# A change to a kernel

A Trainium2 kernel in Tile for eight cores. Each change is traced through the code before it is run; then its result is given, and at the end why.

## The inputs

From the reference program:

~~~python
kernel_name = 'mk_conv_attn_hybrid_d2_conv_nhwc1024_r4_ac42e3'
~~~

The reference program's inputs, by name, type and shape, before any split over the cores:

~~~text
x: bfloat16 [16, 16, 16, 256]
L0_conv_t: bfloat16 [16]
L0_conv_weights1: bfloat16 [16, 16, 16, 2]
L0_conv_ke_weights: bfloat16 [4, 8, 32]
L0_conv_ke_bias: bfloat16 [1, 1, 32]
L1_attn_W_q: bfloat16 [256, 256]
L1_attn_W_k: bfloat16 [256, 256]
L1_attn_W_v: bfloat16 [256, 256]
L1_attn_W_o: bfloat16 [256, 256]
L1_ffn_router_w: bfloat16 [256, 8]
L1_ffn_w_fc: bfloat16 [8, 256, 1024]
L1_ffn_w_proj: bfloat16 [8, 1024, 256]
~~~

## The kernel

This version passes the check below.

~~~python
import math
import ml_dtypes
import numpy as np
import concourse.bass as bass
import concourse.tile as tile
from concourse import mybir
from concourse.replica_groups import (
    PhysicalAddress,
    get_dma_mask_from_physical,
    logical_to_physical_core_id,
)
W = 96
FILL = {0: 3392, 8: 3776, 17: 2688, 37: 1856, 141: 864, 186: 2112, 191: 1344, 200: 896, 214: 160, 225: 896, 230: 608, 231: 96, 233: 896, 234: 4128, 236: 1300, 240: 1100}
F32 = mybir.dt.float32
BF16 = mybir.dt.bfloat16
ALU = mybir.AluOpType
AF = mybir.ActivationFunctionType
AX = mybir.AxisListType
NEG = -1.0e30
class _WarmPE:
    def __init__(self, nc):
        self.nc, self.n, self.zero, self.spare = nc, 0, None, None
    def fill(self):
        cols = FILL.get(self.n, 0) if self.spare is not None else 0
        while cols > 0:
            c = min(cols, 128)
            self.nc.tensor.matmul(self.spare[:, 0:c], self.zero[:, 0:128], self.zero[:, 0:c], start=True, stop=True)
            cols -= c
        self.n += 1
    def matmul(self, *args, **kw):
        self.fill()
        return self.nc.tensor.matmul(*args, **kw)
    def transpose(self, *args, **kw):
        self.fill()
        return self.nc.tensor.transpose(*args, **kw)
def input_shard_spec():
    return {"x": (("core_a", "core_b", "hbm"), None, None, None)}
def _consts():
    P = 128
    l = np.arange(256)
    m = np.arange(16)
    ang = 2 * np.pi * np.outer(l, m) / 256.0
    F = np.concatenate([np.cos(ang), -np.sin(ang)], axis=1)
    sc = np.where(m == 0, 1.0, 2.0) / 256.0
    Gr = (np.cos(ang) * sc).T
    Gi = (-np.sin(ang) * sc).T
    Gi[0] = 0.0
    G = np.concatenate([Gr, Gi], axis=0)
    q = np.arange(P)
    cmask = np.concatenate([np.zeros((P, P)), np.where(q[None, :] <= q[:, None], 0.0, NEG)], axis=1)
    tri = (q[:, None] < q[None, :]).astype(np.float64)
    Fp = F.reshape(2, P, 32).transpose(1, 0, 2).reshape(P, 64)
    Gz = np.zeros((P, 4, 256))
    for g in range(4):
        Gz[32 * g:32 * g + 32, g] = G
    GT = np.tile(G.reshape(32, 2, P).transpose(2, 1, 0), (1, 1, 4)).reshape(P, 256)
    gb = (q[:, None] // 32 == np.arange(4)[None, :])
    Gz = Gz.reshape(P, 1024)
    io = np.tile(np.arange(1, W + 1)[None, :], (P, 1))
    ca = np.concatenate([np.eye(P), Fp], axis=1).astype(ml_dtypes.bfloat16)
    cb = np.concatenate([Gz, cmask, tri, np.ones((P, P)), GT, io], axis=1).astype(ml_dtypes.bfloat16)
    gm = (q[:, None] // 8 == q[None, :] // 8) / 8.0
    half = 16
    fr = np.exp(np.float32(-math.log(10000.0)) * np.arange(half, dtype=np.float32) / np.float32(half)).astype(np.float32)
    ct = np.zeros((32, 3))
    ct[:, 0] = np.concatenate([fr, fr])
    ct[:, 1] = np.concatenate([np.zeros(16), np.full(16, 0.25)])
    ct[:, 2] = np.concatenate([np.zeros(16), np.full(16, np.pi / 2)])
    em = np.zeros((P, 16))
    k = np.arange(32)
    em[:32] = (k[:, None] // 8 == np.arange(16)[None, :] % 4)
    tm = ((q[:, None] // 16) % 4 == np.arange(4)[None, :])
    e8 = np.tile(np.arange(8)[None, :], (P, 1))
    cf = np.concatenate([gm, em, tm, e8, gb], axis=1).astype(np.float32)
    return ca, cb, cf, ct.astype(np.float32)
def kernel(tc, ins, outs):
    nc = tc.nc
    P = 128
    can, cbn, cfn, ctn = _consts()
    ca_d = nc.inline_tensor(can, name="cst_a")
    cb_d = nc.inline_tensor(cbn, name="cst_b")
    cf_d = nc.inline_tensor(cfn, name="cst_f")
    ct_d = nc.inline_tensor(ctn, name="cst_t")
    out = outs[0]
    PE = mybir.EngineType.PE
    from contextlib import ExitStack, nullcontext
    with ExitStack() as st:
        cp = st.enter_context(tc.sbuf_pool(name="cp", bufs=1))
        wp = st.enter_context(tc.sbuf_pool(name="wp", bufs=1))
        sp = st.enter_context(tc.sbuf_pool(name="sp", bufs=2))
        s3 = st.enter_context(tc.sbuf_pool(name="s3", bufs=3))
        ps = st.enter_context(tc.psum_pool(name="ps", bufs=2))
        pz = st.enter_context(tc.psum_pool(name="pz", bufs=1))
        pe = _WarmPE(nc)
        def psum(tag, shape, dt, name):
            return (ps if tag in "abh" else pz).tile(shape, dt, name=name, tag=tag)
        x = []
        xv = ins["x"].rearrange("b t i c -> (b t i) c").rearrange("(n p) c -> p n c", p=P)
        def load(eng, shape, dt, src, name, pool=cp):
            t = pool.tile(shape, dt, name=name)
            eng.dma_start(out=t[:], in_=src)
            return t
        xa = load(nc.sync, [P, 2, 2, 256], BF16, xv.rearrange("p (b n) c -> p b n c", b=2), "xa")
        x = [xa[:, 0], xa[:, 1]]
        ca = load(nc.sync, [P, can.shape[1]], BF16, ca_d[:, :], "ca")
        tb = load(nc.sync, [32, 16], BF16, ins["L0_conv_t"][:].partition_broadcast(32), "tb")
        ct = load(nc.sync, [32, 3], F32, ct_d[:, :], "ct")
        w8 = cp.tile([P, 16, 16, 2], BF16, name="w8")
        nc.sync.dma_start(out=w8[:].rearrange("p o x r -> p (o x r)"),
                          in_=ins["L0_conv_weights1"].rearrange("i o x r -> i (o x r)").partition_broadcast(8))
        cf = load(nc.sync, [P, cfn.shape[1]], F32, cf_d[:, :], "cf")
        keb = load(nc.sync, [32, 32], BF16, ins["L0_conv_ke_weights"].rearrange("h c m -> (h c) m"), "keb")
        kbb = load(nc.sync, [P, 32], BF16,
                   ins["L0_conv_ke_bias"].rearrange("a b m -> (a b m)").partition_broadcast(P), "kbb")
        Wqk = {}
        for nm in ("o", "q", "k", "v"):
            Wqk[nm] = load(nc.gpsimd, [P, 2, 256], BF16, ins["L1_attn_W_" + nm].rearrange("(k p) d -> p k d", p=P), "W" + nm)
        Rb = load(nc.sync, [P, 2, 8], BF16, ins["L1_ffn_router_w"].rearrange("(k p) e -> p k e", p=P), "Rb")
        cb = load(nc.sync, [P, cbn.shape[1]], BF16, cb_d[:, :], "cb")
        wfa = wp.tile([P, 8, 2, 1024], BF16, name="wfa")
        wpa = wp.tile([P, 8, 8, 256], BF16, name="wpa")
        for e in range(8):
            nc.sync.dma_start(out=wfa[:, e], in_=ins["L1_ffn_w_fc"][e].rearrange("(k p) f -> p k f", p=P))
            nc.sync.dma_start(out=wpa[:, e], in_=ins["L1_ffn_w_proj"][e].rearrange("(k p) d -> p k d", p=P))
        wfc = [wfa[:, e] for e in range(8)]
        wpj = [wpa[:, e] for e in range(8)]
        ident = ca[:, 0:128]
        Fm = ca[:, 128:192].rearrange("p (k m) -> p k m", k=2)
        Gz = cb[:, 0:1024].rearrange("p (g l) -> p g l", g=4)
        cmask = cb[:, 1024:1280]
        tri = cb[:, 1280:1408]
        ones = cb[:, 1408:1536]
        GT = cb[:, 1536:1792].rearrange("p (k m) -> p k m", k=2)
        iota1 = cb[:, 1792:1792 + W]
        gm = cf[:, 0:128]
        em = cf[0:32, 128:144]
        tm = cf[:, 144:148]
        e8 = cf[:, 148:156]
        gb = cf[:, 156:160]
        freq, ph4, phs = ct[:, 0:1], ct[:, 1:2], ct[:, 2:3]
        wz = cp.tile([P, 256], BF16, name="wz")
        mh = cp.tile([P, 4], F32, name="mh")
        E = cp.tile([32, 16], F32, name="E")
        wt = cp.tile([P, 2, 16, 2], F32, name="wt")
        WBD = cp.tile([P, 32, 4, 16], BF16, name="WBD")
        WBA = cp.tile([P, 16, 4, 16], BF16, name="WBA")
        ab8 = cp.tile([P, 16, 16], BF16, name="ab8")
        awb = cp.tile([P, 2, 16], BF16, name="awb")
        rn = cp.tile([P, 16, 2], F32, name="rn")
        def timestep():
            v = nc.vector
            a_ = cp.tile([32, 16], F32, name="a_")
            u_ = cp.tile([32, 16], F32, name="u_")
            r_ = cp.tile([32, 16], F32, name="r_")
            v.tensor_scalar(a_[:], tb[:], freq, None, ALU.mult)
            yield
            v.tensor_scalar(u_[:], a_[:], 1.0 / (2 * math.pi), ph4, ALU.mult, ALU.add)
            yield
            MAGIC = 12582912.0
            v.tensor_scalar(u_[:], u_[:], MAGIC, None, ALU.add)
            yield
            v.tensor_scalar(u_[:], u_[:], MAGIC, None, ALU.subtract)
            yield
            C1 = 6.28125
            C2 = float(np.float32(np.round((2 * math.pi - C1) * 2**21) / 2**21))
            C3 = 2 * math.pi - C1 - C2
            src = a_
            for c in (C1, C2, C3):
                v.scalar_tensor_tensor(r_[:], u_[:], -c, src[:], ALU.mult, ALU.add)
                src = r_
                yield
            v.tensor_scalar(r_[:], r_[:], phs, 3.1415925, ALU.add, ALU.min)
            yield
            v.tensor_scalar(r_[:], r_[:], -3.1415925, None, ALU.max)
            nc.scalar.activation(E[:], r_[:], AF.Sin)
        kef = cp.tile([32, 32], F32, name="kef")
        def conv_weights():
            Em = cp.tile([32, 16, 16], F32, name="Em")
            nc.vector.tensor_tensor(Em[:], E[:].unsqueeze(2).to_broadcast([32, 16, 16]),
                                    em.unsqueeze(1).to_broadcast([32, 16, 16]), ALU.mult)
            pt = psum("h", [P, 2, 32], F32, "pt")
            for h in range(2):
                pe.matmul(pt[:, h, :], Em[:].rearrange("k t i -> k (t i)")[:, h * 128:(h + 1) * 128], kef[:],
                                 start=True, stop=True)
            return pt
        def conv_weights2(pt):
            nc.vector.tensor_tensor(wt[:].rearrange("p h x r -> p h (x r)"), pt[:],
                                    kbb[:].unsqueeze(1).to_broadcast([P, 2, 32]), ALU.add)
        w8r = w8[:].rearrange("p o x r -> p (x r) o")
        def expand(t):
            if t == 1:
                nc.scalar.activation(WBD[:, :, t, :], w8r, AF.Copy, scale=tm[:, t:t + 1])
            else:
                nc.vector.tensor_scalar(WBD[:, :, t, :], w8r, tm[:, t:t + 1], None, ALU.mult)
        a8 = cp.tile([P, 16, 16], F32, name="a8")
        sq8 = cp.tile([P, 16, 16, 2], F32, name="sq8")
        def abs_weights():
            nc.scalar.activation(sq8[:], w8[:], AF.Square)
        def abs_weights2():
            nc.gpsimd.tensor_tensor(a8[:], sq8[:, :, :, 0], sq8[:, :, :, 1], ALU.add)
        def expand_abs():
            for t in range(4):
                nc.vector.tensor_scalar(WBA[:, :, t, :], ab8[:], tm[:, t:t + 1], None, ALU.mult)
        def conv_norm():
            sq = cp.tile([P, 2, 16, 2], F32, name="sq")
            nc.vector.tensor_tensor(sq[:], wt[:], wt[:], ALU.mult)
            aw = cp.tile([P, 2, 16], F32, name="aw")
            nc.vector.tensor_tensor(aw[:], sq[:, :, :, 0], sq[:, :, :, 1], ALU.add)
            nc.scalar.activation(awb[:], aw[:], AF.Sqrt)
            nc.scalar.preload_act_table(AF.Exp)
        def conv_norm2():
            pn = psum("h", [P, 16, 2], F32, "pn")
            for xx in range(16):
                for g in range(2):
                    r = slice(64 * g, 64 * g + 64)
                    pe.matmul(pn[r, xx, :], WBA[r, xx].rearrange("p t o -> p (t o)"), awb[r, :, xx],
                                     start=True, stop=True)
            nc.vector.tensor_scalar(rn[:], pn[:], 1e-12, 1.0, ALU.add, ALU.max)
            nc.vector.reciprocal(rn[:], rn[:])
        WoT = cp.tile([P, 2, 256], BF16, name="WoT")
        A = cp.tile([P, 2, 256], BF16, name="A")
        B = cp.tile([P, 2, 264], BF16, name="B")
        Rc = cp.tile([P, 2, 8], F32, name="Rc")
        Rhl = cp.tile([P, 2, 16], BF16, name="Rhl")
        GRhl = cp.tile([P, 4, 16], BF16, name="GRhl")
        Rf = cp.tile([P, 2, 8], F32, name="Rf")
        def router_a():
            pR = psum("h", [P, 8], F32, "pR")
            for k in range(2):
                pe.matmul(pR[:], ones, Rb[:, k, :], start=(k == 0), stop=(k == 1))
            return pR
        def router_b(pR):
            for k in range(2):
                nc.vector.scalar_tensor_tensor(Rc[:, k, :], pR[:], -1.0 / 256, Rf[:, k, :], ALU.mult, ALU.add)
            nc.vector.tensor_copy(Rhl[:, :, 0:8], Rc[:])
            nc.vector.tensor_tensor(Rhl[:, :, 8:16], Rc[:], Rhl[:, :, 0:8], ALU.subtract)
        def router_c():
            pGR = psum("h", [P, 8], F32, "pGR")
            i = 0
            for h in range(2):
                for k in range(2):
                    pe.matmul(pGR[:], GT[:, k, :], Rhl[:, k, 8 * h:8 * h + 8], start=(i == 0), stop=(i == 3))
                    i += 1
            pWR = psum("b", [P, 2, 16], F32, "pWR")
            for ek in range(2):
                for dk in range(2):
                    pe.matmul(pWR[:, ek, :], Wqk["o"][:, dk, ek * 128:(ek + 1) * 128], Rhl[:, dk, :],
                                     start=(dk == 0), stop=(dk == 1))
            return pGR, pWR
        WR = cp.tile([P, 2, 8], F32, name="WR")
        GR = cp.tile([P, 4, 8], F32, name="GR")
        wrh = cp.tile([P, 2, 8], F32, name="wrh")
        WRhl = cp.tile([P, 2, 2, 8], BF16, name="WRhl")
        def router_d(pGR, pWR):
            nc.vector.tensor_copy(wrh[:], pWR[:, :, 0:8])
            gbb = gb.unsqueeze(2).to_broadcast([P, 4, 8])
            nc.vector.tensor_tensor(GR[:], pGR[:].unsqueeze(1).to_broadcast([P, 4, 8]), gbb, ALU.mult)
            nc.vector.tensor_tensor(WR[:], pWR[:, :, 8:16], wrh[:], ALU.add)
            nc.vector.tensor_copy(GRhl[:, :, 0:8], GR[:])
            nc.vector.tensor_tensor(GRhl[:, :, 8:16], GR[:], GRhl[:, :, 0:8], ALU.subtract)
            nc.vector.tensor_copy(WRhl[:, 0], WR[:])
            nc.vector.tensor_tensor(WRhl[:, 1], WR[:], WRhl[:, 0], ALU.subtract)
        def router_e():
            pBR = psum("h", [P, 2, 8], F32, "pBR")
            for dk in range(2):
                i = 0
                for h in range(2):
                    for ek in range(2):
                        pe.matmul(pBR[:, dk, :], Wqk["v"][:, ek, dk * 128:(dk + 1) * 128], WRhl[:, h, ek, :],
                                         start=(i == 0), stop=(i == 3))
                        i += 1
            nc.vector.tensor_copy(B[:, :, 256:264], pBR[:])
        def weight_products0():
            pw = psum("h", [P, 2, 256], BF16, "pw")
            for ek in range(2):
                for dk in range(2):
                    pe.transpose(pw[:, dk, ek * 128:(ek + 1) * 128], Wqk["o"][:, ek, dk * 128:(dk + 1) * 128], ident)
            nc.scalar.copy(WoT[:], pw[:])
        def weight_products1():
            pA = psum("h", [P, 2, 256], F32, "pA")
            for dk in range(2):
                for ek in range(2):
                    pe.matmul(pA[:, dk, :], Wqk["q"][:, ek, dk * 128:(dk + 1) * 128], Wqk["k"][:, ek, :],
                                     start=(ek == 0), stop=(ek == 1))
            nc.scalar.activation(A[:], pA[:], AF.Copy, scale=1.0 / 16)
        def weight_products2():
            pB = psum("h", [P, 2, 256], F32, "pB")
            for dk in range(2):
                for ek in range(2):
                    pe.matmul(pB[:, dk, :], Wqk["v"][:, ek, dk * 128:(dk + 1) * 128], WoT[:, ek, :],
                                     start=(ek == 0), stop=(ek == 1))
            nc.scalar.copy(B[:, :, 0:256], pB[:])
        xT = cp.tile([P, 2, 2, 256], BF16, name="xT")
        def conv_px():
            pxs = []
            for b in range(2):
                px = psum("ab"[b], [P, 2, 256], BF16, "px")
                for k in range(2):
                    for n in range(2):
                        pe.transpose(px[:, k, n * 128:(n + 1) * 128], x[b][:, n, k * 128:(k + 1) * 128], ident)
                pxs.append(px)
            return pxs
        def conv_front(pxs, fill):
            gst = cp.tile([P, 2, 2, 2], F32, name="gst")
            bs = cp.tile([P, 2, 2, 6], F32, name="bs")
            for b in range(2):
                for k in range(2):
                    nc.vector.bn_stats(bs[:, b, k, :], pxs[b][:, k, :])
                nc.scalar.copy(xT[:, b], pxs[b][:])
            for b in range(2):
                for k in range(2):
                    nc.vector.bn_aggr(gst[:, b, k, :], bs[:, b, k, :])
                    fill()
            gs4 = gst[:].rearrange("p b k s -> p (b k) s")
            g2 = cp.tile([P, 4], F32, name="g2")
            nc.vector.tensor_tensor(g2[:], gs4[:, :, 0], gs4[:, :, 0], ALU.mult)
            fill()
            nc.vector.tensor_tensor(gs4[:, :, 1], gs4[:, :, 1], g2[:], ALU.add)
            for _ in range(5):
                fill()
            return gs4
        def conv_pg(gs4):
            pg = psum("g", [P, 4, 2], F32, "pg")
            pe.matmul(pg[:].rearrange("p a b -> p (a b)"), gm, gs4.rearrange("p a b -> p (a b)"),
                             start=True, stop=True)
            return pg
        def conv_front2(pg, fill):
            gs = cp.tile([P, 4, 2], F32, name="gs")
            nc.vector.tensor_copy(gs[:], pg[:])
            gv = cp.tile([P, 4], F32, name="gv")
            nc.vector.tensor_tensor(gv[:], gs[:, :, 0], gs[:, :, 0], ALU.mult)
            nc.vector.scalar_tensor_tensor(gv[:], gs[:, :, 1], 1e-5, gv[:], ALU.add, ALU.subtract)
            grs = cp.tile([P, 4], F32, name="grs")
            nc.gpsimd.tensor_tensor(grs[:], gv[:], mh[:], ALU.pow)
            nm = cp.tile([P, 2, 4], BF16, name="nm")
            nc.vector.tensor_scalar(nm[:, 0, :], gs[:, :, 0], -1.0, None, ALU.mult)
            nc.vector.scalar_tensor_tensor(nm[:, 1, :], gs[:, :, 0], -1.0, nm[:, 0, :], ALU.mult, ALU.subtract)
            fill()
            Fs = cp.tile([P, 2, 2, 32], BF16, name="Fs")
            for b in range(2):
                nc.vector.tensor_tensor(Fs[:, b], Fm, grs[:, 2 * b:2 * b + 2].unsqueeze(2).to_broadcast([P, 2, 32]),
                                        ALU.mult)
            return nm, Fs
        def conv_mid(nm, Fs):
            pf = psum("g", [P, 2, 2, 2, 16], F32, "pf")
            for b in range(2):
                first = True
                for j in range(2):
                    for k in range(2):
                        pe.matmul(pf[:, b].rearrange("p n r x -> p n (r x)"),
                                         nm[:, j, 2 * b + k:2 * b + k + 1].to_broadcast([P, P]),
                                         Fs[:, b, k, :].unsqueeze(1).to_broadcast([P, 2, 32]),
                                         start=(first and b == 0), stop=False, skip_group_check=True)
                        first = False
                for n in range(2):
                    for k in range(2):
                        pe.matmul(pf[:, b, n].rearrange("p r x -> p (r x)"), xT[:, b, k, n * 128:(n + 1) * 128],
                                         Fs[:, b, k, :], start=False, stop=(k == 1), skip_group_check=True)
            return pf
        Z = cp.tile([P, 16, 3, 2, 2], BF16, name="Z")
        def conv_mid2(pf):
            t1 = cp.tile([P, 2, 2, 2, 16], F32, name="t1")
            t2 = cp.tile([P, 2, 2, 2, 16], F32, name="t2")
            wre = wt[:, :, :, 0].unsqueeze(2).to_broadcast([P, 2, 2, 16])
            wim = wt[:, :, :, 1].unsqueeze(2).to_broadcast([P, 2, 2, 16])
            for b in range(2):
                nc.vector.tensor_tensor(t1[:, b], pf[:, b], wre, ALU.mult)
                nc.vector.tensor_tensor(t2[:, b], pf[:, b], wim, ALU.mult)
            zv = Z[:].rearrange("p x c b h -> p c b h x")
            nc.vector.tensor_tensor(zv[:, 1], t1[:, :, :, 0, :], t2[:, :, :, 1, :], ALU.subtract)
            nc.vector.tensor_tensor(zv[:, 2], t1[:, :, :, 1, :], t2[:, :, :, 0, :], ALU.add)
            nc.vector.scalar_tensor_tensor(zv[:, 0], t1[:, :, :, 1, :], -1.0, t2[:, :, :, 0, :], ALU.mult, ALU.subtract)
        def conv_mix(po):
            for xx in range(16):
                for ri in range(2):
                    for g in range(2):
                        r = slice(64 * g, 64 * g + 64)
                        pe.matmul(po[r, xx], WBD[r, 2 * xx + ri].rearrange("p t o -> p (t o)"),
                                         Z[r, xx, 1 - ri:3 - ri].rearrange("p c b h -> p (c b h)"),
                                         start=(ri == 0), stop=(ri == 1))
        def conv_back(po):
            OF = cp.tile([P, 2, 2, 2, 16], BF16, name="OF")
            pov = po[:].rearrange("p x (r b h) -> p b h r x", r=2, b=2)
            rnb = rn[:].rearrange("p x h -> p h x").unsqueeze(2).to_broadcast([P, 2, 2, 16])
            for b in range(2):
                nc.vector.tensor_tensor(OF[:, b], pov[:, b], rnb, ALU.mult)
            yield
            pot = psum("g", [P, P], BF16, "pot")
            pe.transpose(pot[:], OF[:].rearrange("p b h r x -> p (b h r x)"), ident)
            OFT = cp.tile([P, P], BF16, name="OFT")
            nc.vector.tensor_copy(OFT[:], pot[:])
            pc = {}
            for b in range(2):
                pc[b] = [psum("ab"[b], [P, 256], F32, "pc") for n in range(2)]
                for n in range(2):
                    pe.matmul(pc[b][n][:], ident, x[b][:, n, :], start=True, stop=False)
            yield
            for b in range(2):
                for n in range(2):
                    pe.matmul(pc[b][n][:], OFT[:], Gz[:, 2 * b + n, :], start=False, stop=True)
            yield pc, OFT
        def token_logits(OFT):
            tl = psum("g", [P, 4, 8], F32, "tlp")
            for g in range(4):
                b, n = divmod(g, 2)
                for k in range(2):
                    for h in range(2):
                        pe.matmul(tl[:, g, :], xT[:, b, k, n * 128:(n + 1) * 128], Rhl[:, k, 8 * h:8 * h + 8],
                                         start=(k == 0 and h == 0), stop=False)
                for h in range(2):
                    pe.matmul(tl[:, g, :], OFT[:], GRhl[:, g, 8 * h:8 * h + 8], start=False, stop=(h == 1))
            t = cp.tile([P, 2, 2, 8], F32, name="tl")
            nc.scalar.copy(t[:].rearrange("p b n e -> p (b n) e"), tl[:])
            return t
        def ln_stats(src, rs_out, nm):
            mv = cp.tile([P, 2, 2], F32, name="mv" + nm)
            bs = sp.tile([P, 2, 6], F32, name="bs2")
            for n in range(2):
                nc.vector.bn_stats(bs[:, n, :], src[n])
            for n in range(2):
                nc.vector.bn_aggr(mv[:, n, :], bs[:, n, :])
            ve = cp.tile([P, 2], F32, name="ve" + nm)
            nc.vector.tensor_scalar(ve[:], mv[:, :, 1], 1e-5, None, ALU.add)
            nc.gpsimd.tensor_tensor(rs_out[:], ve[:], mh[:, 0:2], ALU.pow)
            return mv
        def ln_apply(src, dst, mv, rs, nm, late=False):
            if late:
                for n in range(2):
                    nc.gpsimd.tensor_scalar(dst[:, n, :], src[n], mv[:, n, 0:1], rs[:, n:n + 1], ALU.subtract, ALU.mult)
                return
            nmr = cp.tile([P, 1], F32, name="nmr" + nm)
            nc.vector.scalar_tensor_tensor(nmr[:], mv[:, 1, 0:1], -1.0, rs[:, 1:2], ALU.mult, ALU.mult)
            nc.vector.tensor_scalar(dst[:, 0, :], src[0], mv[:, 0, 0:1], rs[:, 0:1], ALU.subtract, ALU.mult)
            nc.scalar.activation(dst[:, 1, :], src[1], AF.Identity, bias=nmr[:], scale=rs[:, 1:2])
        T2s, lgs, Ms = {}, {}, {}
        def mask(b, pS):
            if b:
                both = psum("g", [P, 384], F32, "pS")
            for qt in (1, 0):
                kv = 128 * (qt + 1)
                pS[qt] = both[:, 256 - 256 * qt:384 - 128 * qt] if b else psum("h", [P, 256], F32, "pS")
                pe.matmul(pS[qt][:, :kv], ident, cmask[:, 256 - kv:256], start=(b == 0 or qt == 1), stop=False,
                          skip_group_check=True)
        def attn_stage(b, pc, tl):
            tg = "ab"[b]
            xn = cp.tile([P, 2, 256], BF16, name=f"xn{b}")
            rs1 = cp.tile([P, 2], F32, name=f"rs1{b}")
            src = [t[:] for t in pc]
            mv = ln_stats(src, rs1, f"1{b}")
            yield
            ln_apply(src, xn, mv, rs1, f"1{b}")
            T1 = cp.tile([P, 2, 256], F32, name=f"T1{b}")
            for n in range(2):
                nc.scalar.copy(T1[:, n, :], pc[n][:])
            xnT = cp.tile([P, 2, 256], BF16, name=f"xnT{b}")
            yield
            pxt = psum("hg"[b], [P, 2, 256], BF16, "pxt")
            for n in range(2):
                if n:
                    yield
                for k in range(2):
                    pe.transpose(pxt[:, k, n * 128:(n + 1) * 128], xn[:, n, k * 128:(k + 1) * 128], ident)
            nc.vector.tensor_copy(xnT[:], pxt[:])
            pS, V = {}, cp.tile([P, 2, 264], BF16, name=f"V{b}")
            mask(b, pS)
            yield
            uT = cp.tile([P, 2, 256], BF16, name=f"uT{b}")
            pu = [psum(tg, [P, 256], F32, "pu") for _ in range(2)]
            for dk in range(2):
                for k in range(2):
                    pe.matmul(pu[dk][:], A[:, k, dk * 128:(dk + 1) * 128], xnT[:, k, :],
                                     start=(k == 0), stop=(k == 1))
            nc.scalar.copy(uT[:, 0, :], pu[0][:])
            nc.scalar.copy(uT[:, 1, :], pu[1][:])
            yield
            def values(n):
                pv = psum(tg, [P, 264], F32, "pv")
                for k in range(2):
                    pe.matmul(pv[:], xnT[:, k, n * 128:(n + 1) * 128], B[:, k, :],
                                     start=(k == 0), stop=(k == 1))
                nc.scalar.copy(V[:, n, :], pv[:])
            values(0)
            for qt in (1, 0):
                kv = 128 * (qt + 1)
                for k in range(2):
                    pe.matmul(pS[qt][:, :kv], uT[:, k, qt * 128:(qt + 1) * 128],
                                     xnT[:, k, :kv], start=False, stop=(k == 1), skip_group_check=True)
            values(1)
            yield
            T2 = cp.tile([P, 2, 256], F32, name=f"T2{b}")
            lg = cp.tile([P, 2, 8], F32, name=f"lg{b}")
            nmx, pr, sm, rsm, prT, pO = {}, {}, {}, {}, {}, {}
            for qt in (1, 0):
                kv = 128 * (qt + 1)
                nmx[qt] = sp.tile([P, 1], F32, name="nmx")
                nc.vector.tensor_reduce(nmx[qt][:], pS[qt][:, :kv], AX.X, ALU.max, negate=True)
                pr[qt] = sp.tile([P, 256], BF16, name="pr")
                sm[qt] = sp.tile([P, 1], F32, name="sm")
                exps[b] = nc.scalar.activation(pr[qt][:, :kv], pS[qt][:, :kv], AF.Exp, bias=nmx[qt][:],
                                               accum_out=sm[qt][:])
            yield
            for qt in (1, 0):
                kv = 128 * (qt + 1)
                rsm[qt] = sp.tile([P, 1], F32, name="rsm")
                nc.vector.reciprocal(rsm[qt][:], sm[qt][:])
                pT = psum(tg, [P, 256], BF16, "pT")
                for kt in range(qt + 1):
                    pe.transpose(pT[:, kt * 128:(kt + 1) * 128], pr[qt][:, kt * 128:(kt + 1) * 128], ident)
                prT[qt] = sp.tile([P, 256], BF16, name="prT")
                (nc.scalar.copy if qt else nc.vector.tensor_copy)(prT[qt][:, :kv], pT[:, :kv])
            yield
            for qt in (1, 0):
                pO[qt] = psum("h" if b == 0 else "bg"[qt], [P, 264], F32, "pO")
                for kt in range(qt + 1):
                    pe.matmul(pO[qt][:], prT[qt][:, kt * 128:(kt + 1) * 128], V[:, kt, :],
                                     start=(kt == 0), stop=(kt == qt))
                nc.vector.scalar_tensor_tensor(lg[:, qt, :], pO[qt][:, 256:264], rsm[qt][:], tls[0][:, b, qt, :], ALU.mult, ALU.add)
                nc.vector.scalar_tensor_tensor(T2[:, qt, :], pO[qt][:, 0:256], rsm[qt][:], T1[:, qt, :], ALU.mult, ALU.add)
            T2s[b], lgs[b] = T2, lg
            yield
        exps, tls, Cs, wss, Ps = {}, {}, {}, {}, {}
        def route_stage(b):
            tg = "ab"[b]
            T2, lg = T2s[b], lgs[b]
            top = cp.tile([P, 2, 8], F32, name=f"top{b}")
            tix = cp.tile([P, 2, 8], mybir.dt.uint32, name=f"tix{b}")
            for n in (1, 0):
                nc.vector.max(top[:, n, :], lg[:, n, :])
            xn2 = cp.tile([P, 2, 256], BF16, name=f"xn2{b}")
            rs2 = cp.tile([P, 2], F32, name=f"rs2{b}")
            src = [T2[:, 0, :], T2[:, 1, :]]
            mv = ln_stats(src, rs2, f"2{b}")
            for n in (1, 0):
                nc.vector.max_index(tix[:, n, :], top[:, n, :], lg[:, n, :])
            yield
            OH = cp.tile([P, 2, 2, 8], F32, name=f"OH{b}")
            nc.vector.tensor_tensor(OH[:], e8.unsqueeze(1).unsqueeze(1).to_broadcast([P, 2, 2, 8]),
                                    tix[:, :, 0:2].unsqueeze(3).to_broadcast([P, 2, 2, 8]), ALU.is_equal)
            M = cp.tile([P, 2, 8], BF16, name=f"M{b}")
            nc.vector.tensor_tensor(M[:], OH[:, :, 0, :], OH[:, :, 1, :], ALU.add)
            pp = psum(tg, [P, 2, 8], F32, "pp")
            pe.matmul(pp[:].rearrange("p a b -> p (a b)"), tri, M[:].rearrange("p a b -> p (a b)"),
                             start=True, stop=False, skip_group_check=True)
            pe.matmul(pp[:, 1, :], ones, M[:, 0, :], start=False, stop=True, skip_group_check=True)
            ln_apply(src, xn2, mv, rs2, f"2{b}", late=b)
            P1 = cp.tile([P, 2, 8], BF16, name=f"P1{b}")
            nc.vector.scalar_tensor_tensor(P1[:], pp[:], 1.0, M[:], ALU.add, ALU.mult)
            Pm = cp.tile([P, 2, 8, W], BF16, name=f"Pm{b}")
            def onehot(e0, e1):
                for n in range(2):
                    nc.vector.tensor_tensor(Pm[:, n, e0:e1], iota1.unsqueeze(1).to_broadcast([P, e1 - e0, W]),
                                            P1[:, n, e0:e1].unsqueeze(2).to_broadcast([P, e1 - e0, W]), ALU.is_equal)
            onehot(0, 2)
            Ms[b], Ps[b] = (xn2, Pm), (M, P1)
            yield
            dl = cp.tile([P, 2], F32, name=f"dl{b}")
            nc.vector.tensor_tensor(dl[:], top[:, :, 0], top[:, :, 1], ALU.subtract)
            nc.vector.tensor_tensor(dl[:], dl[:], rs2[:], ALU.mult)
            th = cp.tile([P, 2], F32, name=f"th{b}")
            nc.scalar.activation(th[:], dl[:], AF.Tanh, scale=0.5)
            cw = cp.tile([P, 2, 2], F32, name=f"cw{b}")
            nc.vector.tensor_scalar(cw[:, :, 0], th[:], 0.5, 0.5, ALU.mult, ALU.add)
            nc.vector.tensor_scalar(cw[:, :, 1], th[:], -0.5, 0.5, ALU.mult, ALU.add)
            nc.vector.tensor_tensor(OH[:], OH[:], cw[:].unsqueeze(3).to_broadcast([P, 2, 2, 8]), ALU.mult)
            Cb = cp.tile([P, 2, 8], BF16, name=f"C{b}")
            nc.vector.tensor_tensor(Cb[:], OH[:, :, 0, :], OH[:, :, 1, :], ALU.add)
            for e in range(2, 8, 2):
                onehot(e, e + 2)
            Cs[b] = Cb
        def slot_weights(b):
            xn2, Pm = Ms[b]
            pws = psum("g", [W, 8], F32, "pws")
            for e in range(8):
                for n in range(2):
                    pe.matmul(pws[:, e:e + 1], Pm[:, n, e, :], Cs[b][:, n, e:e + 1], start=(n == 0), stop=(n == 1))
            ws = cp.tile([W, 8], F32, name=f"ws{b}")
            nc.vector.tensor_copy(ws[:], pws[:])
            wss[b] = ws
        xes, PTs, hTs, yTs, accs = {}, {}, {}, {}, {}
        def gather(s):
            b, e = divmod(s, 8)
            xn2, Pm = Ms[b]
            pg = psum("g", [P, 2, 2 * W], F32, "pgt")
            for k in range(2):
                for n in range(2):
                    pe.matmul(pg[:, k, :], xn2[:, n, k * 128:(k + 1) * 128],
                                     Pm[:, n, e:e + 2, :].rearrange("p e w -> p (e w)"), start=(n == 0), stop=(n == 1))
            xe = sp.tile([P, 2, 2 * W], BF16, name="xe")
            nc.vector.tensor_copy(xe[:], pg[:])
            for i in range(2):
                xes[s + i] = xe[:, :, i * W:(i + 1) * W]
        def weights_t(s):
            b, e = divmod(s, 8)
            Pm = Ms[b][1]
            ptr = psum("ab"[s // 8], [W, 2, 2, 128], BF16, "ptr")
            for i in range(2):
                for n in range(2):
                    pe.transpose(ptr[:, i, n, :], Pm[:, n, e + i, :], ident)
            PT = s3.tile([W, 2, 2, 128], BF16, name="PT")
            nc.vector.tensor_copy(PT[:], ptr[:])
            for i in range(2):
                PTs[s + i] = PT[:, i]
        def fc(s, hb):
            e = s % 8
            if hb == 0:
                hTs[s] = sp.tile([P, 8, W], BF16, name="hT")
            ph = psum("h", [P, 4, W], F32, "ph")
            for f4 in range(4):
                f = hb * 4 + f4
                for k in range(2):
                    pe.matmul(ph[:, f4, :], wfc[e][:, k, f * 128:(f + 1) * 128], xes[s][:, k, :],
                                     start=(k == 0), stop=(k == 1))
            with nullcontext():
                nc.scalar.activation(hTs[s][:, hb * 4:hb * 4 + 4, :], ph[:], AF.Gelu)
        def proj(s):
            e = s % 8
            py = psum("a", [P, 2, W], F32, "py")
            for dd in range(2):
                for f in range(8):
                    pe.matmul(py[:, dd, :], wpj[e][:, f, dd * 128:(dd + 1) * 128], hTs[s][:, f, :],
                                     start=(f == 0), stop=(f == 7))
            yT = sp.tile([P, 2, W], BF16, name="yT")
            nc.vector.tensor_copy(yT[:], py[:])
            yTs[s] = yT
        def proj_direct(s):
            e = s % 8
            py = psum("a", [W, 256], F32, "pyd")
            for f in range(8):
                pe.matmul(py[:], hTs[s][:, f, :], wpj[e][:, f, :], start=(f == 0), stop=(f == 7))
            y = s3.tile([W, 256], BF16, name="y")
            nc.vector.tensor_scalar(y[:], py[:], wss[s // 8][:, e:e + 1], None, ALU.mult)
            yTs[s] = y
        def yback(s):
            pyt = psum("ab"[s // 8], [W, 256], BF16, "pyt")
            for dd in range(2):
                pe.transpose(pyt[:, dd * 128:(dd + 1) * 128], yTs[s][:, dd, :], ident)
            y = s3.tile([W, 256], BF16, name="y")
            nc.vector.tensor_scalar(y[:], pyt[:], wss[s // 8][:, s % 8:s % 8 + 1], None, ALU.mult)
            yTs[s] = y
        def scatter(s):
            b, e = divmod(s, 8)
            if e == 0:
                accs[b] = psum("acc", [P, 2, 256], F32, "acc")
            acc = accs[b]
            for n in range(2):
                pe.matmul(acc[:, n, :], PTs[s][:, n, :], yTs[s][:], start=(e == 0 and n == 0), stop=(e == 7),
                                 skip_group_check=True)
        def max_count():
            pk = psum("g", [1, 2, 8], F32, "pk")
            for b in range(2):
                for n in range(2):
                    pe.matmul(pk[:, b, :], ones[:, 0:1], Ps[b][0][:, n, :], start=(n == 0), stop=(n == 1))
            mc = cp.tile([1, 1], mybir.dt.int32, name="mc")
            nc.vector.tensor_reduce(mc[:], pk[:].rearrange("p b e -> p (b e)"), AX.X, ALU.max)
            return mc
        def overflow(mc):
            cnt = nc.values_load(mc[:], min_val=0, max_val=256, skip_runtime_bounds_check_because="a count of 256 tokens")
            Cm = cp.tile([P, 8, 4], F32, name="Cm")
            xT2 = cp.tile([P, 2, 512], BF16, name="xT2")
            hD = cp.tile([P, 8, 512], BF16, name="hD")
            with tc.If(cnt > W):
                for b in range(2):
                    xn2 = Ms[b][0]
                    nc.vector.scalar_tensor_tensor(Cm[:, :, 2 * b:2 * b + 2].rearrange("p e n -> p n e"), Ps[b][1][:], W + 0.5,
                                                   Cs[b][:], ALU.is_gt, ALU.mult)
                    ptx = psum("b", [P, 2, 256], BF16, "ptx")
                    for n in range(2):
                        for k in range(2):
                            pe.transpose(ptx[:, k, n * 128:(n + 1) * 128], xn2[:, n, k * 128:(k + 1) * 128], ident)
                    nc.vector.tensor_copy(xT2[:, :, 256 * b:256 * b + 256], ptx[:])
                with tc.For_i(0, 8) as e:
                    for f in range(8):
                        pd = psum("h", [P, 512], F32, "pd")
                        for k in range(2):
                            pe.matmul(pd[:], wfa[:, bass.ds(e, 1), k, f * 128:(f + 1) * 128].rearrange("p a f -> p (a f)"),
                                             xT2[:, k, :], start=(k == 0), stop=(k == 1))
                        nc.scalar.activation(hD[:, f, :], pd[:], AF.Gelu)
                    for b in range(2):
                        for n in range(2):
                            pye = psum("b", [P, 256], F32, "pye")
                            for f in range(8):
                                pe.matmul(pye[:], hD[:, f, (2 * b + n) * 128:(2 * b + n + 1) * 128],
                                                 wpa[:, bass.ds(e, 1), f, :].rearrange("p a f -> p (a f)"),
                                                 start=(f == 0), stop=(f == 7))
                            nc.vector.scalar_tensor_tensor(
                                T2s[b][:, n, :], pye[:], Cm[:, bass.ds(e, 1), 2 * b + n:2 * b + n + 1].rearrange("p a f -> p (a f)"),
                                T2s[b][:, n, :], ALU.mult, ALU.add)
        evs = [cp.tile([P, 7, 2, 256], BF16, name="every0")]
        evs += [cp.tile([P, 7, 1, 256], BF16, name=f"every1{n}") for n in range(2)]
        def send(b, cc):
            acc, T2 = accs[b], T2s[b]
            parts = [(0, 2)] if b == 0 else [(0, 1), (1, 2)]
            mine = []
            for n0, n1 in parts:
                m = cp.tile([P, n1 - n0, 256], BF16, name=f"mine{b}{n0}")
                for n in range(n0, n1):
                    nc.vector.tensor_tensor(m[:, n - n0, :], acc[:, n, :], T2[:, n, :], ALU.add)
                mine.append(m)
            slots = [0] if b == 0 else [1, 2]
            for arm in tc.SwitchCoreId([mybir.EngineType.Pool], n=128):
                rank = arm.logical % 8
                base = arm.logical - rank
                phys = [logical_to_physical_core_id(base + r, 0, trn_type="TRN2") for r in range(8)]
                dst = PhysicalAddress.from_phys(phys[0])
                masks = [get_dma_mask_from_physical(p, phys[0]) for p in phys]
                if rank == 0 and b == 0:
                    cc.wait_entry_barrier(synchronizes=[t[:] for t in evs])
                for i, m in zip(slots, mine):
                    ev = evs[i]
                    if rank:
                        cc.remote_dma(ev[:, rank - 1], m[:], remote_sem=cc.sems[i], pid=dst.pnc, routing_id=dst.rid,
                                      dma_engine_mask=masks[rank])
                    else:
                        cc.wait_inc(cc.sems[i], sum(m.bit_count() for m in masks[1:]), acquire=[ev[:]])
            of = out.rearrange("b t i c -> (b t i) c").rearrange("(r b n p) c -> b p r n c", r=8, b=2, p=P)
            if b == 0:
                nc.sync.dma_start(out=of[b][:, 0], in_=mine[0][:])
                for r in range(1, 8):
                    nc.sync.dma_start(out=of[b][:, r], in_=evs[0][:, r - 1])
            else:
                for n, eng in ((0, nc.sync), (1, nc.scalar)):
                    eng.dma_start(out=of[b][:, 0, n], in_=mine[n][:, 0])
                for n, eng in ((0, nc.sync), (1, nc.scalar)):
                    eng.dma_start(out=of[b][:, 1:8, n], in_=evs[1 + n][:, :, 0])
        def step(s, more=()):
            if s < 16:
                fc(s, 0)
            if 3 <= s < 19:
                scatter(s - 3)
            if s < 16:
                fc(s, 1)
            for m in more:
                m()
            if s % 2 == 1 and s + 1 < 16:
                gather(s + 1)
            if 2 <= s < 18:
                if s - 2 < 15:
                    yback(s - 2)
            if s % 2 == 0 and s < 16:
                weights_t(s)
            if 1 <= s < 17:
                (proj if s - 1 < 15 else proj_direct)(s - 1)
        V_, S_, G_ = mybir.EngineType.DVE, mybir.EngineType.Activation, mybir.EngineType.Pool
        with tc.manual_schedule(engines={PE, V_, S_, G_}):
            nc.vector.memset(wz[:], 0.0)
            pe.zero = wz
            pe.spare = psum("acc", [P, 128], F32, "warm")
            nc.gpsimd.memset(mh[:], -0.5)
            nc.scalar.preload_act_table(AF.Sin)
            ts = timestep()
            pxs = conv_px()
            gs4 = conv_front(pxs, lambda: next(ts, None))
            for _ in ts:
                pass
            expand(1)
            pg = conv_pg(gs4)
            weight_products0()
            abs_weights()
            weight_products1()
            nc.gpsimd.tensor_copy(kef[:], keb[:])
            nc.gpsimd.tensor_copy(Rf[:], Rb[:])
            nc.scalar.preload_act_table(AF.Sqrt)
            pt = [None]
            def fill():
                expand(0)
                pt[0] = conv_weights()
                expand(2)
            nm, Fs = conv_front2(pg, fill)
            abs_weights2()
            for t in evs:
                nc.gpsimd.memset(t[:].rearrange("p r n c -> p (r n c)"), 0.0)
            expand(3)
            pf = conv_mid(nm, Fs)
            conv_weights2(pt[0])
            pR = router_a()
            conv_mid2(pf)
            nc.scalar.activation(ab8[:].rearrange("p x o -> p o x"), a8[:], AF.Sqrt)
            conv_norm()
            po = psum("a", [P, 16, 8], F32, "po")
            conv_mix(po)
            expand_abs()
            router_b(pR)
            conv_norm2()
            cbk = conv_back(po)
            next(cbk)
            pGR, pWR = router_c()
            next(cbk)
            pc, OFT = next(cbk)
            router_d(pGR, pWR)
            at = [attn_stage(b, pc[b], None) for b in range(2)]
            next(at[0])
            weight_products2()
            router_e()
            next(at[1])
            next(at[0])
            tls[0] = token_logits(OFT)
            ro0, ro1 = route_stage(0), route_stage(1)
            while T2s.get(0) is None:
                next(at[0])
                next(at[1])
            next(ro0)
            for _ in at[1]:
                pass
        with tc.collective(replica_groups=[list(range(8))], shared_outs=[t[:] for t in evs], sems=3) as cc:
            with tc.manual_schedule(engines={PE}):
                next(ro0)
                gather(0)
                next(ro0, None)
                for s in range(11):
                    if s == 3:
                        pe.spare = None
                    step(s, {2: [lambda: slot_weights(0), lambda: next(ro1), lambda: next(ro1), lambda: next(ro1, None)],
                             7: [lambda: slot_weights(1)]}.get(s, ()))
                    if s == 7:
                        mc = max_count()
            overflow(mc)
            send(0, cc)
            with tc.manual_schedule(engines={PE}):
                for s in range(11, 19):
                    step(s)
            send(1, cc)
~~~

## The check

Each version is built for the chip and then run in the instruction-level simulator with its race detector on. The run must end, and the outputs must be finite and agree with the reference within bounds. A version can fail by a data race, a semaphore race, a deadlock, NaN or inf, wrong values, a read of memory that it has not written, or a refusal by the build. The simulator fills memory that was never written with NaN and refuses most reads of bytes that still belong to an earlier tile. Tile gives a tile its slot at its first write; tiles of one tag take their slots in the order in which the code first writes them, while other ready work may be reordered; a deadlock over slots is found when the kernel is built.

## Change 1, to the kernel above

~~~diff
--- before.py
+++ after.py
@@ -543,6 +543,7 @@
                              start=True, stop=False, skip_group_check=True)
             pe.matmul(pp[:, 1, :], ones, M[:, 0, :], start=False, stop=True, skip_group_check=True)
             ln_apply(src, xn2, mv, rs2, f"2{b}", late=b)
+            yield
             P1 = cp.tile([P, 2, 8], BF16, name=f"P1{b}")
             nc.vector.scalar_tensor_tensor(P1[:], pp[:], 1.0, M[:], ALU.add, ALU.mult)
             Pm = cp.tile([P, 2, 8, W], BF16, name=f"Pm{b}")
@@ -564,9 +565,11 @@
             nc.vector.tensor_tensor(OH[:], OH[:], cw[:].unsqueeze(3).to_broadcast([P, 2, 2, 8]), ALU.mult)
             Cb = cp.tile([P, 2, 8], BF16, name=f"C{b}")
             nc.vector.tensor_tensor(Cb[:], OH[:, :, 0, :], OH[:, :, 1, :], ALU.add)
+            Cs[b] = Cb
             for e in range(2, 8, 2):
+                yield
                 onehot(e, e + 2)
-            Cs[b] = Cb
+            yield
         def slot_weights(b):
             xn2, Pm = Ms[b]
             pws = psum("g", [W, 8], F32, "pws")
@@ -802,15 +805,19 @@
             for _ in at[1]:
                 pass
         with tc.collective(replica_groups=[list(range(8))], shared_outs=[t[:] for t in evs], sems=3) as cc:
-            with tc.manual_schedule(engines={PE}):
+            with tc.manual_schedule(engines={PE, V_, S_}):
+                for _ in range(3):
+                    next(ro0)
+                gather(0)
                 next(ro0)
-                gather(0)
-                next(ro0, None)
+                mid = {2: [lambda: slot_weights(0)], 7: [lambda: slot_weights(1)]}
+                end = {0: [ro0, ro1], 1: [ro0, ro1], 2: [ro1, ro1], 3: [ro1], 4: [ro1], 5: [ro1]}
                 for s in range(11):
                     if s == 3:
                         pe.spare = None
-                    step(s, {2: [lambda: slot_weights(0), lambda: next(ro1), lambda: next(ro1), lambda: next(ro1, None)],
-                             7: [lambda: slot_weights(1)]}.get(s, ()))
+                    step(s, mid.get(s, ()))
+                    for r in end.get(s, ()):
+                        next(r)
                     if s == 7:
                         mc = max_count()
             overflow(mc)
~~~

### Trace

1. The hunks, in order.
 - Hunk 1: a `yield` goes between `ln_apply(...)` and `P1` in `route_stage`. It touches the lifetime of `pp` (PSUM tag "a" for b=0, "b" for b=1, two slots each).
 - Hunk 2: `Cs[b] = Cb` moves above the one-hot loop, a `yield` precedes each `onehot(e, e + 2)`, and one ends the body. It touches `Pm`, `Cb` and the generator's length.
 - Hunk 3: the PE-only block becomes `engines={PE, V_, S_}`. `ro0` and `ro1` are advanced by new counts, in the loop through `end`. It touches when `Pm`, `Cs`, `Ms`, `Ps` and `wss` are written, and the Vector and Scalar order. No tile, shape, operand or semaphore is new.

2. Segments of `route_stage`, as cut by the yields.
 - Seg 1: `max`, `ln_stats`, `max_index`.
 - Seg 2: `OH`, `M`, the `pp` matmuls, `ln_apply`.
 - Seg 3: `P1`, `Pm`, `onehot(0, 2)`, `Ms`/`Ps`.
 - Seg 4: `dl` to `Cb`, `Cs`, then the yield of e=2.
 - Seg 5: `onehot(2,4)`. Seg 6: `onehot(4,6)`. Seg 7: `onehot(6,8)`, then the final yield.
 Seven `next` calls end on a yield; an eighth would raise StopIteration.

3. Does a bare `next(r)` run past the end? For `ro0`: one call in the first block, three in `for _ in range(3)`, one after `gather(0)`, one at s=0, one at s=1, which is 7. For `ro1`: s=0 one, s=1 one, s=2 two, s=3, 4 and 5 one each, which is 7. Neither overruns, and both run every segment.

4. Is a slice of `Pm` for b=0 read before it is written?
 - `gather(0)` reads experts 0:2 after segs 2 to 4; seg 3 wrote them and set `Ms[0]`.
 - Seg 5 then writes 2:4 before the loop. At s=1 `gather(s + 1)` is `gather(2)`, reading 2:4.
 - Seg 6 (4:6) is issued at the end of s=0; `gather(4)` runs at s=3.
 - Seg 7 (6:8) is issued at the end of s=1; `gather(6)` runs at s=5.
 - `weights_t(0)`, (2), (4), (6) run at s=0, 2, 4, 6, each after its slice.
 - `slot_weights(0)` reads all eight experts and `Cs[0]` at s=2, through `mid`. Seg 7 came at the end of s=1, so this is the tightest reader, and the writer is ahead of it in the code.
 `wss[0]` is set there, and `yback(0)` at s=2 follows the `more` calls inside `step`.

5. The same for b=1.
 - Seg 1 at s=0 reads `T2s[1]` and `lgs[1]`, set when `for _ in at[1]` drained in the earlier block.
 - Segs 3 and 4 at the end of s=2 set `Ms[1]`, `Ps[1]` and `Cs[1]`. Segs 5, 6 and 7 come at the ends of s=3, 4 and 5.
 - `slot_weights(1)` at s=7 reads everything after seg 7. `gather(8)` follows in that step.
 - `weights_t(8)` at s=8, `gather(10)` at s=9 and `weights_t(10)` at s=10 find their slices.
 - `max_count` after s=7 needs `Ps[1][0]`, which is `M` from seg 2.
 Nothing is read under a name without bytes.

6. Moving `Cs[b] = Cb`: it stores a handle after the `tensor_tensor` that writes `Cb`. The readers are `slot_weights` and `overflow`, later in the code, so the dependency on that write is tracked as before.

7. Can the longer life of `pp` close a cycle over PSUM slots? For b=0, segs 2 and 3 run back to back, with no other tag "a" tile between. For b=1, `pp` is written at the end of s=1 and read by `P1` at the end of s=2. Within s=2 the tiles are `ph` on "h", `pws` on "g", `py` on "a", and `pyt` and `ptr` on "a" too, since `"ab"[s // 8]` gives "a" for s below 8. No "b" tile is asked for between, and "b" has two slots. The next "b" users are `ptr` at s=8 and the ones in `overflow`. This closes.

8. Tag "g" has one slot. The order is `gather(0)`, `gather(2)` at s=1, `pws` at s=2, `gather(4)` at s=3, and so on to `pws` at s=7, `gather(8)`, `pk`. Each is evacuated by a Vector copy or reduce written right after its matmuls, so each release precedes the next first write on the fixed Vector order.

9. Tag "acc" has one slot. `pe.spare` holds the "warm" tile until `pe.spare = None` at s=3. `scatter(0)` first writes `accs[0]` inside `step(3)`. The `pp` matmuls of `ro1` shift the filler counter a little, but `fill` tests `self.spare is not None`, so no filler touches "warm" from s=3 on, whatever `n` is. The fillers write only that bank, so by the Trainium skill's PSUM page their `first_mm` clears no bits of another tile's bank.

10. Can fixed Vector and Scalar order deadlock against PE? All three then follow the code order. It is enough if every wait they have, on data or on a slot, points to an earlier line.
 - `hT` (two slots): `fc(s,0)` needs `hT[s-2]` released; its last reader `proj(s-2)` is in step s-1.
 - `yT` (two): `proj(s-1)` in step s needs `yT[s-3]`, read by `yback(s-3)` in step s-1.
 - `PT` (three, by pairs): pair s is last read by `scatter(s+1)` at step s+4, and its slot is wanted again at step s+6.
 - `y` (three): `yback(s-2)` in step s needs `y[s-5]`, read by `scatter(s-5)` in step s-2.
 - `xe` (two, by pairs): `gather(s+1)` at odd s needs the pair two earlier, starting at s-3; its last `fc` is in step s-2.
 - `bs2` (two): `ro1` takes the fourth tile and needs the second, of attention b=1, long aggregated.
 No wait points forward.

11. GpSimd stays free. It runs the `pow` into `rs2` and, for b=1 through `late=b`, the two `tensor_scalar` into `xn2`. Their inputs come from seg 1 and from `T2`, all earlier. Their first readers, the `rs2` multiply in seg 4 and `gather(8)`, are cross-engine dependencies that Tile covers with semaphores. All operands are SBUF, so the PSUM ban on GpSimd is not met. The remote sends come after the block and depend on `mine`, so they do not feed back into it.

12. One-hot writes now interleave with PE reads of other slices of one `Pm`. Even if the tracker treated the tile coarsely, the extra waits go from a later access to an earlier one, for example seg 6 on `gather(0)`. That costs time and makes no cycle. The Scalar queue also mixes `Tanh` with `Gelu`; the Trainium skill says a load is put before each activation whose set is not active, so values hold.

13. Values: the same operations act on the same operands. `OH` is scaled in place in seg 4, after seg 2 read it for `M`, on one engine with tracked order. `overflow` and `send` see finished `T2s`, `Cs` and `Ps`.

14. Weighing: no fault was found. The riskiest access is `slot_weights(0)` at s=2 over all of `Pm`, closed by `end` entry `1: [ro0, ro1]`, which issues `onehot(6,8)` first. What remains is the builder's handling of a wider manual block inside the collective. The forecast is a pass.

Verdict before the run: it passes the check (chance of passing: 90 in 100).

### Result

The version passed the check.

## Why change 1 passed

A near version read memory that it had not written, or went out of bounds:

~~~text
concourse.bass_interp.WorkerFailure: Worker process crashed during simulation: 1 (exit code 1), 2 (exit code 1), 3 (exit code 1), 4 (exit code 1), 5 (exit code 1), 6 (exit code 1), 7 (exit code 1), 8 (exit code 1)
Worker 1 raised RuntimeError: Attempt to read data for sbuf tensor Pm0_893 (id: 124) accessed memory that's uninitialized
(The other workers' errors are in this exception's `raised`, and on stderr.)
~~~

From that version to this one:

~~~diff
--- before.py
+++ after.py
@@ -812,5 +812,5 @@
                 next(ro0)
                 mid = {2: [lambda: slot_weights(0)], 7: [lambda: slot_weights(1)]}
-                end = {0: [ro1], 1: [ro1, ro0], 2: [ro1, ro1], 3: [ro0], 4: [ro1], 5: [ro1], 6: [ro1]}
+                end = {0: [ro0, ro1], 1: [ro0, ro1], 2: [ro1, ro1], 3: [ro1], 4: [ro1], 5: [ro1]}
                 for s in range(11):
                     if s == 3:
~~~

The easiest place to break is `slot_weights(0)`, run through `mid` at s=2. It reads `Pm[:, n, e, :]` for all eight experts, while the change spreads the one-hot writes over several `next` calls.

`ro0` gets one call in the earlier block, three in `for _ in range(3)` and one after `gather(0)`; the fifth writes experts 2:4. Here `end` advances `ro0` after s=0 (4:6) and after s=1 (6:8), so `Pm` for b=0 is whole before s=2.

In the near version `end` advances `ro0` after s=1 (4:6) and only after s=3 (6:8). At s=2 `slot_weights(0)` would read 6:8 with no write before it. The message reports such a read: `sbuf tensor Pm0_893` "accessed memory that's uninitialized". It names the tile, not the slice or the reader; `slot_weights(0)` is the reader by the count, since `gather(6)` comes at s=5. Its schedule for `ro1` is complete after s=6, before `slot_weights(1)` at s=7, which fits `Pm0` being named.

The rule comes from the check and the message: for most reads, the matmul reads of `Pm` in `slot_weights(0)` among them, each byte must be written, in the order of the code, before it is read. Outside loops, Tile derives a read's dependency on a write only from a write already written in the code.

On a chip. No chip run of this version is shown, and a pass in the simulator leaves that open.

The trace in hindsight. The forecast was right. Steps 3 and 4 decided it, counting seven calls per generator and finding `slot_weights(0)` the tightest reader.

Step 11 is false in "Their first readers, the `rs2` multiply in seg 4": `ln_apply` in seg 2 reads `rs2` first, on GpSimd for b=1 and on Vector (`nmr`) for b=0. The order still holds, as the `pow` is in seg 1.

Step 7 is incomplete in "`ptr` at s=8 and the ones in `overflow`": `yback(8)` also takes "b", at s=10; the conclusion stands.

The result settles step 14's doubt about the wider manual block inside the collective, for the build and the simulator only.

To carry over. When a generator that fills a tile in slices is cut by more yields, count the `next` calls up to each reader, and start with the reader that takes every slice at once.
